# A change to a kernel

A Trainium2 kernel in raw Bass. Each change is traced through the code before it is run; then its result is given, and at the end why.

## The inputs

From the reference program:

~~~python
kernel_name = 'mk_adaln_d1_jaxref_r4_5ee368'
~~~

The reference program's inputs, by name, type and shape:

~~~text
L0_attn_x: float32 [4, 512, 512]
L0_attn_wq: float32 [512, 3072]
L0_attn_wkv_a: float32 [512, 192]
L0_attn_wkv_b: float32 [128, 4096]
L0_attn_wo: float32 [2048, 512]
L0_ffn_wa: float32 [512, 16]
L0_ffn_rg: float32 [16, 512, 256]
L0_ffn_rgb: float32 [16, 256]
L0_ffn_rw1: float32 [16, 512, 256]
L0_ffn_rb1: float32 [16, 256]
L0_ffn_rw2: float32 [16, 256, 512]
L0_ffn_rb2: float32 [16, 512]
L0_ffn_sg: float32 [2, 512, 256]
L0_ffn_sgb: float32 [2, 256]
L0_ffn_sw1: float32 [2, 512, 256]
L0_ffn_sb1: float32 [2, 256]
L0_ffn_sw2: float32 [2, 256, 512]
L0_ffn_sb2: float32 [2, 512]
L0_c: float32 [4, 512]
L0_wmod: float32 [512, 3072]
~~~

## The kernel

This version passes the check below. Parts that the changes do not touch are left out, as marked.

~~~python
from contextlib import ExitStack
import numpy as np
import concourse.bass as bass
from concourse import mybir
ALU = mybir.AluOpType
ACT = mybir.ActivationFunctionType
AX = mybir.AxisListType
F32 = mybir.dt.float32
F32R = mybir.dt.float32r
BF16 = mybir.dt.bfloat16
I32 = mybir.dt.int32
U32 = mybir.dt.uint32
B, S, D = 4, 512, 512
H, NOPE, ROPE, VD, LORA = 16, 128, 64, 128, 128
E, SH, F = 16, 2, 256
# ... lines 16 to 18 left out
TB = S // P
NT = B * TB
# ... lines 21 to 25 left out
TOP = 2
PB = P
NBLK = (B * S * TOP - E) // PB + E
# ... lines 29 to 39 left out
class Kernel:
    def __init__(self, nc, ctx, ins, out):
# ... lines 42 to 58 left out
        self.xs_d = d("xs_d", [NBLK * PB, D], F32)
        self.y_d = d("y_d", [NBLK * PB, D], F32)
# ... lines 61 to 80 left out
class Front:
# ... lines 82 to 93 left out
    def stats(self, nc, dve, b, x, seen):
# ... lines 95 to 105 left out
        nc.vector.tensor_scalar(self.ve[:, :], self.mv[:, :, 1], EPS, None, ALU.add).then_inc(self.var_ok, 1)
    def norm(self, nc, dve, b, x):
        dve.wait_ge(self.rstd_ok, b + 1)
        for t in range(TB):
            m = nc.vector.tensor_scalar(x[:, t], x[:, t], self.mv[:, t, 0:1], self.rs[:, t:t + 1], ALU.subtract, ALU.mult)
# ... lines 111 to 114 left out
class Batch:
# ... lines 116 to 135 left out
    def raw(self, sp, b, e, q, shared):
        g_, w_, d_ = ("sg", "sw1", "sw2") if shared else ("rg", "rw1", "rw2")
# ... lines 138 to 166 left out
def stage_front(K, N, X, A, W, modcol):
# ... lines 168 to 180 left out
    with ExitStack() as ctx:
# ... lines 182 to 190 left out
        hf = N.acc[:, 0:2]
        cf = N.acc[:, 2]
        kr = N.acc[:, 3]
        qc = N.t[:, :, :].rearrange("p (a b) n -> p a b n", a=2)
        qr = N.h[:, :, :].rearrange("p (a b) n -> p a b n", a=2)
        tab = N.rows
        cs, csg = N.t[0:B, 0], N.t[0:B, 1]
        maskf = N.acc[:, 3, 0:P]
# ... lines 199 to 228 left out
        def sync(sp):
# ... lines 230 to 282 left out
            sp.dma_start(N.rows[:, :, :], K.ins["c_rope"].rearrange("a p n -> p a n")).then_inc(t_in, 16)
# ... lines 284 to 329 left out
        def gpsimd(pool):
            def add(b, g):
                pool.wait_ge(q_rd, b * NG + g + 3)
                nc.gpsimd.tensor_tensor(qr[:, g % 2, 0], qc[:, 0, 0], qc[:, 1, 1], ALU.subtract)
                nc.gpsimd.tensor_tensor(qr[:, g % 2, 1], qc[:, 0, 1], qc[:, 1, 0], ALU.add).then_inc(rot, 1)
# ... lines 335 to 345 left out
            for b in range(B):
                for g in range(NG):
                    add(b, g)
# ... lines 349 to 439 left out
        def vector(dve):
# ... lines 441 to 448 left out
            def h_whole_low(b, c):
                v = b % 2
                dve.wait_ge(h_hi, b * DC + c + 1)
                nc.vector.tensor_scalar(hf[:, c % 2], px[:, c % 2], mc[:, v, 1, c:c + 1], mc[:, v, 0, c:c + 1],
                                        ALU.mult, ALU.add).then_inc(h_full, 1)
# ... lines 454 to 461 left out
            def mod_row(v):
# ... lines 463 to 466 left out
                if v == 4:
                    nc.vector.tensor_scalar(m, pr, 1.0, None, ALU.add).then_inc(mod_ev, 1)
# ... lines 469 to 471 left out
                if v in (2, 5):
                    ch.after(nc.vector.tensor_scalar(W.msgn[:, :], m, 0.0, 2.0, ALU.is_ge, ALU.mult))
                    ch.after(nc.vector.tensor_scalar(W.msgn[:, :], W.msgn[:, :], -1.0, None, ALU.add))
                    ch.after(nc.vector.tensor_tensor(m, m, W.msgn[:, :], ALU.mult))
                    ch.after(nc.vector.tensor_scalar(m, m, 0.25, None, ALU.max))
                    ch.after(nc.vector.tensor_tensor(m, m, W.msgn[:, :], ALU.mult))
# ... lines 478 to 481 left out
            def rope_key(b):
                dve.wait_ge(cp, b * 2 + 2)
                dve.wait_ge(rot, b * NG + 1)
                nc.vector.tensor_tensor(qc[:, 0, 0], pc[:, 1], tab[:, 2], ALU.mult)
                nc.vector.tensor_tensor(qc[ROPE:P, 1, 0], pc[0:ROPE, 1], tab[0:ROPE, 3], ALU.mult)
                nc.vector.tensor_tensor(qc[0:ROPE, 1, 0], pc[ROPE:P, 1], tab[ROPE:P, 3], ALU.mult).then_inc(k_rd, 1)
                dve.wait_ge(k_rd, b + 2)
                nc.vector.tensor_tensor(kr, qc[:, 0, 0], qc[:, 1, 0], ALU.add).then_inc(k_rot, 1)
# ... lines 490 to 496 left out
            def rotate(b, g):
# ... lines 498 to 500 left out
                for k in range(2):
                    m = nc.vector.tensor_tensor(qc[:, k], src, tab[:, k:k + 1].broadcast_to([P, 2, S]), ALU.mult)
# ... lines 503 to 507 left out
            nc.vector.tensor_tensor(csg, csg, cs, ALU.mult).then_inc(silu, 1)
# ... lines 509 to 523 left out
            nc.vector.tensor_scalar(W.mrow[:, 1], pm[0:B], 1.0, None, ALU.add).then_inc(row_ok, 1)
# ... lines 525 to 672 left out
class SecondNorm:
    def __init__(self, K, ctx):
        self.K = K
        sb = lambda n, s, d: K.sb(n, s, d, ctx)
        self.acc = sb("n_acc", [P, TB, D], F32)
# ... lines 678 to 680 left out
        self.rows = sb("n_rows", [P, 4, D], F32)
# ... lines 682 to 692 left out
    def prepare(self, pool):
# ... lines 694 to 696 left out
        nc.gpsimd.memset(self.acc[:, :, :], 0.0).then_inc(self.acc_used, 1)
# ... lines 698 to 701 left out
        self.chain.after(nc.gpsimd.tensor_tensor(self.b2[:, :], self.t[:, 0], self.t[:, 1], ALU.add))
    def load(self, pool, b):
        K = self.K
        pool.dma_start(self.x[:, :, :], K.ins["L0_attn_x"][b].rearrange("(t p) n -> p t n", p=P)).then_inc(self.loaded, 16)
        pool.dma_start(self.rows[:, :, :].rearrange("p v n -> p (v n)"),
                       K.mod_d[b:b + 1, 2 * D:6 * D].broadcast_to([P, 4 * D])).then_inc(self.loaded, 16)
    def steps(self, pool, b, n, base, freed=None, ready=None, held=None):
# ... lines 709 to 711 left out
        size = 1 if freed is None else TB
        def tiles(out, a, b_, op, sem, size=size):
            for i in range(0, TB, size):
                ins = tt(out[:, i:i + size], a[:, i:i + size], b_(i), op)
                if sem is ch.sem:
                    ins.then_inc(sem, 1)
                    ch.n += 1
            if sem is ch.sem:
# ... lines 720 to 722 left out
        row = lambda v, n=size: lambda i: self.rows[:, v:v + 1].broadcast_to([P, n, D])
        tile_of = lambda src, n=size: lambda i: src[:, i:i + n]
        tiles(t, self.acc, row(0), ALU.mult, ch.sem)
        if freed is None:
            nc.gpsimd.memset(self.acc[:, :, :], 0.0).then_inc(self.acc_used, 1)
        else:
            pool.sem_inc(freed, 1)
        tiles(x, t, tile_of(x), ALU.add, self.x1_ok)
        pool.wait_ge(self.var_ok, n + 1)
        ch.after(tt(self.rs[:, :], self.ve[:, :], self.half[:, :], ALU.pow))
        if held is not None:
            pool.wait_ge(*held)
        for i in range(TB):
            nc.gpsimd.tensor_scalar(self.h[:, i], self.x[:, i], self.mv[:, i, 0:1], self.rs[:, i:i + 1],
                                    ALU.subtract, ALU.mult).then_inc(ch.sem, 1)
            ch.n += 1
        pool.wait_ge(ch.sem, ch.base + ch.n)
        tiles(h, h, row(2), ALU.mult, ch.sem)
        tiles(h, h, row(1), ALU.add, ch.sem)
        if ready is None:
# ... lines 743 to 745 left out
        tiles(t, h, lambda i: self.b2[:, :].unsqueeze(1).broadcast_to([P, 1, D]), ALU.add, ch.sem, 1)
        tiles(t, t, row(3, 1), ALU.mult, ch.sem, 1)
        tiles(base, x, tile_of(t, 1), ALU.add, ch.sem, 1)
# ... lines 749 to 752 left out
    def stats(self, dve, n, fresh=True):
# ... lines 754 to 762 left out
        nc.vector.tensor_scalar(self.ve[:, :], self.mv[:, :, 1], EPS, None, ALU.add).then_inc(self.var_ok, 1)
def stage_attention(K, N, X, A, front, rotated, mask_z):
    nc = K.nc
    front_sync, front_gpsimd, front_scalar, front_vector, front_tensor, last_query, last_rows = front
    PAIRS = H // 2
# ... lines 768 to 772 left out
    with ExitStack() as ctx:
# ... lines 774 to 785 left out
        acc = N.acc
# ... lines 787 to 811 left out
        rest = [(B * PAIRS - 2, 2), (B * PAIRS - 2, 3)] + [(B * PAIRS - 1, t) for t in range(TB)]
# ... lines 813 to 849 left out
        with nc.Block() as block:
            @block.sync
            def _(sp):
                load_w = lambda g, u: A.load_w(sp, g, u)
                load_q = lambda g, u: A.load_q(sp, g, u)
                raw = lambda b, e, q, shared: A.raw(sp, b, e, q, shared)
# ... lines 856 to 920 left out
            def _(pool):
# ... lines 922 to 943 left out
                for r in range(0, NBLK, TB):
                    n = min(TB, NBLK - r)
                    pool.wait_ge(pv, 4 + r // TB)
                    pool.dma_start(K.xs_d[r * P:(r + n) * P].rearrange("(t p) n -> p t n", p=P), N.h[:, 0:n]).then_inc(N.xs_zero, 16)
                pool.wait_ge(N.xs_zero, 16 * (-(-NBLK // TB)))
# ... lines 949 to 972 left out
            def _(act):
# ... lines 974 to 990 left out
                def p_high(g):
                    for k, (src, dst, _) in enumerate(groups):
                        act.wait_ge(pt, g * 3 + k + 1)
                        nc.scalar.activation(pT[:, 0, dst], src, ACT.Copy).then_inc(p_hi, 1)
# ... lines 995 to 1024 left out
            def _(dve):
# ... lines 1026 to 1034 left out
                def softmax(g, between):
                    for i in range(TB):
# ... lines 1037 to 1039 left out
                        nc.vector.tensor_tensor_reduce(out=pr[i], in0=score[i][:, 0:w], in1=mask[:, S - w:S], scale=-1.0,
                                                       scalar=3e38, op0=ALU.add, op1=ALU.min,
# ... lines 1042 to 1045 left out
                def q_low(g):
                    dve.wait_ge(q_hi, g + 1)
                    nc.vector.scalar_tensor_tensor(out=qT[:, 1], in0=psX[:, :], scalar=SCALE, in1=qT[:, 0].bitcast(F32),
                                                   op0=ALU.mult, op1=ALU.subtract).then_inc(q_lo, 1)
# ... lines 1050 to 1052 left out
                def p_low(g):
                    for k, (src, dst, _) in enumerate(groups):
                        dve.wait_ge(p_hi, g * 3 + k + 1)
                        nc.vector.tensor_tensor(pT[:, 1, dst], src, pT[:, 0, dst].bitcast(F32), ALU.subtract).then_inc(p_lo, 1)
# ... lines 1057 to 1059 left out
                def add_out(n, t, src=psZ[:, :]):
# ... lines 1061 to 1064 left out
                    nc.vector.tensor_tensor(acc[:, t], src, acc[:, t], ALU.add).then_inc(ac, 1)
                def pair(n, v, early, last, phase, norm):
                    for u in range(2):
# ... lines 1068 to 1083 left out
                        if norm is not None:
# ... lines 1085 to 1090 left out
                for i, (n, t) in enumerate(rest):
                    add_out(n, t, ends[i % 2])
            @block.tensor
            def _(pe):
# ... lines 1095 to 1128 left out
                def transposes(g):
                    pe.wait_ge(nr, g * 4 + 4)
                    for k, (dst, _, parts) in enumerate(groups):
                        for j, o in parts:
                            for i in range(j, TB):
                                m = nc.tensor.transpose(dst[:, o + (i - j) * P:o + (i - j + 1) * P],
                                                        pr[i][:, j * P:(j + 1) * P], K.ident[:, :])
                        m.then_inc(pt, 1)
                def output(n, v, t, dst=psZ[:, :], ahead=0):
# ... lines 1138 to 1141 left out
                    split3(nc, dst, [(oT[:, v * 2 + u, 0, q], oT[:, v * 2 + u, 1, q], mh[:, v, u, 0], mh[:, v, u, 1])
# ... lines 1143 to 1167 left out
                for i, (n, t) in enumerate(rest):
                    output(n, n % 2, t, ends[i % 2], 1 if i else 0)
def stage_ffn(K, N, w1):
    nc = K.nc
    NU = SH * FC
    LAST = B - 1
    RS = 3
    XS = 4
    NA = 8
    NS = E + E * E + NBLK + P
    JL = NBLK // XS
    with ExitStack() as ctx:
        sb = lambda n, s, d, c=ctx: K.sb(n, s, d, c)
        w2 = sb("s_w2", [P, SH, FC, 2, D], F32R)
        ring1 = sb("s_ring1", [P, B, DC, 2, S], F32R)
        ring2 = sb("s_ring2", [P, RS, FC, 2, D], F32R)
        hT = ring1
        yT = ring2[:, 1:RS].rearrange("p r f s n -> p (r f) s n")
        got = ring1[:, 0:RS].rearrange("p r c s n -> p (r c s) n").bitcast(F32)
        ys = sb("s_y", [P, 2, D], F32)
        gbr = sb("s_gb", [P, D], F32)
        with ExitStack() as own:
            lt = sb("s_lt", [2 * E, S], F32, own)
        oh = sb("s_oh", [P, XS, P], F32R)
        with ExitStack() as own:
            hx = sb("s_hx", [P, 2, TB, D], F32, own)
        with ExitStack() as own:
            xT = sb("s_xT", [P, 2, 2, DC, PB], F32R, own)
            eT = sb("s_eT", [P, 2, 2, FC, PB], F32R, own)
            bs = sb("s_bs", [P, 2, 2 * F], F32R, own)
        at = sb("s_at", [P, NA, D], F32)
        bst = lt[0:2 * SH, 0:F]
        bT = sb("s_bT", [P, FC, 2 * SH], F32)
        waf = sb("s_waf", [P, DC, E], F32)
        wa = sb("s_wa", [P, DC, P], F32R)
        two = sb("s_two", [2 * E, E], F32)
        wt = sb("s_wt", [P, TOP, NT], F32)
        pos = sb("s_pos", [P, TOP, NT], I32)
        be1, slot = sb("s_be1", [P, NBLK], I32), sb("s_slot", [P, NBLK], I32)
        lead = sb("s_lead", [P, E], I32)
        sel = sb("s_sel", [P, NBLK], F32)
        row = sb("s_row", [P, 2], F32)
        tri, ones = sb("s_tri", [P, P], BF16), sb("s_ones", [P, P], BF16)
        mb = sb("s_mb", [P, NT, E], BF16)
        m1, m2, mt = sb("s_m1", [P, NT], F32), sb("s_m2", [P, NT], F32), sb("s_mt", [P, NT], F32)
        cnti = sb("s_cnti", [P, 2, E], I32)
        nb, first, base = sb("s_nb", [P, E], F32), sb("s_first", [P, E], F32), sb("s_base", [P, E], F32)
        bef = sb("s_bef", [P, 2, NBLK], F32)
        bt = N.acc
        small = N.rows[:, 0, 0:NS]
        trif = N.rows[:, 1, 0:P]
        braw = N.rows[0:48, 2:4]
        xg = N.rows
        free = N.t[:, :, :].rearrange("p t n -> p (t n)")
        wide = lambda n: free[:, n * NT * E:(n + 1) * NT * E].rearrange("p (t e) -> p t e", e=E)
        af, oh1, oh2, t1, rank = (wide(n) for n in range(5))
        tt = free[:, 5 * NT * E:5 * NT * E + E * E].rearrange("p (e f) -> p e f", f=E)
        cmp = free[:, 0:NBLK * E].rearrange("p (k e) -> p k e", e=E)
        yo = N.t[:, 0:2]
        y2 = N.t[:, 3].rearrange("p (u f) -> p u f", u=2)
        rev = small[:, 0:E]
# ... lines 1229 to 1236 stand in the diff
        px = K.ps("s_px", [P, S], F32, ctx)
        pl = K.ps("s_pl", [P, S], F32, ctx)
        pr, pn = pl[:, 0:NT * E], pl[:, NT * E:NT * E + E]
        py = pl[:, 0:FC * PB]
        pgf = pg[:, :, :, :].rearrange("p a b n -> p (a b) n")
        sem = lambda n: K.sem("s_" + n)
        many = lambda n, c: [K.sem(f"s_{n}{i}") for i in range(c)]
        hx_in, sw1_in, sw2_in, wa_in = many("hx_in", 2), [K.shared_in, sem("sw1_in1")], many("sw2_in", SH), sem("wa_in")
        gb_in, bt_in, bt_out, c_in, br_in = sem("gb_in"), sem("bt_in"), sem("bt_out"), sem("c_in"), sem("br_in")
        h3_ok, acc_free, base3 = sem("h3_ok"), sem("acc_free"), sem("base3")
        bias_t, bias_ok, wa_hi, wa_ok = sem("bias_t"), sem("bias_ok"), sem("wa_hi"), sem("wa_ok")
        x_t, h_hi, h_lo = sem("x_t"), sem("h_hi"), sem("h_lo")
        lg, lt_ok, lg_t, wa_zero = sem("lg"), sem("lt_ok"), sem("lg_t"), sem("wa_zero")
        gate, up, ge, y_ok, y_hi, y_lo = sem("gate"), sem("up"), sem("ge"), sem("y_ok"), sem("y_hi"), sem("y_lo")
        sh_o, so_ok, base_ok = sem("sh_o"), sem("so_ok"), sem("base_ok")
        dch, sig, mb_ok, ranks, zero = sem("dch"), sem("sig"), sem("mb_ok"), sem("ranks"), sem("zero")
        pos_ok, tab_ok = sem("pos_ok"), sem("tab_ok")
        xs_out = many("xs_out", B)
        pre1_in, pre2_in, rw1_in, rw2_in = many("pre1_in", RS), many("pre2_in", RS), many("rw1_in", RS), many("rw2_in", RS)
        landed1, landed2 = sem("landed1"), sem("landed2")
        x_in, tr, x_hi, x_lo = many("x_in", XS), sem("tr"), sem("x_hi"), sem("x_lo")
        bs_zero, bs_hi, bs_ok, oh_ok = sem("bs_zero"), sem("bs_hi"), sem("bs_ok"), sem("oh_ok")
        fo, eg, em, et, e_hi, e_lo = sem("fo"), sem("eg"), sem("em"), sem("et"), sem("e_hi"), sem("e_lo")
        step_e, step_p = sem("step_e"), sem("step_p")
        oo, yo_ok, y_out = sem("oo"), sem("yo_ok"), many("y_out", 2)
        r_in, s_in, g4_in = many("r_in", NT), many("s_in", LAST - 1), sem("g4_in")
        a_ok, cch, o_ok, o_out = sem("a_ok"), sem("cch"), sem("o_ok"), many("o_out", NA)
        N.sems("s_")
        turn = lambda c, b: b * DC + c
        spot = lambda c, b: po[:, 1] if b and c % 2 else (px[:, :] if b else pgf[:, c])
        def blocks(eng, step):
            for u in range(XS):
                step(0, u)
            with eng.Fori(1, JL - 1) as j:
                for u in range(XS):
                    step(j, u)
            for j in (JL - 1, JL):
                for u in range(XS):
                    if j * XS + u < NBLK:
                        step(j, u)
        def left(j, u, n):
            return not isinstance(j, int) or j * XS + u + n < NBLK
        def past(j, u, n):
            return not isinstance(j, int) or j * XS + u >= n
        tiles_m = [[], [0, 1], [2, 3], [4, 5]]
        tiles_t = [[6, 7], [8, 9], [10, 11], [12, 13]]
        tiles_e = [14, 15]
        with nc.Block() as block:
            @block.sync
            def _(sp):
                def rows(b, s):
                    sp.dma_start(hx[:, s], K.h2_d[b * S:(b + 1) * S].rearrange("(t p) n -> p t n", p=P)).then_inc(hx_in[s], 16)
                def weights(dst1, dst2, e, s1, s2):
                    if dst1 is not None:
                        sp.dma_start(dst1.rearrange("p c s n -> p (c s n)").bitcast(F32),
                                     K.w1s_d[e].rearrange("p c s n -> p (c s n)")).then_inc(s1, 16)
                    if dst2 is not None:
                        sp.dma_start(dst2.rearrange("p f s n -> p (f s n)").bitcast(F32),
                                     K.w2s_d[e].rearrange("p f s n -> p (f s n)")).then_inc(s2, 16)
                def sums(b):
                    sp.dma_start(bt[:, :, :], K.base_d[b].rearrange("t p n -> p t n")).then_inc(bt_in, 16)
                def gbs(b):
                    sp.dma_start(gbr[:, :], K.mod_d[b:b + 1, 5 * D:6 * D].broadcast_to([P, D])).then_inc(gb_in, 16)
                def keep(b):
                    sp.wait_ge(base_ok, b * TB + TB)
                    sp.dma_start(K.sum_d[b].rearrange("t p n -> p t n"), bt[:, :, :]).then_inc(bt_out, 16)
                def load_x(k, u):
                    sp.dma_start(xg[:, u], K.xs_d[bass.ds(k * PB, PB), :]).then_inc(x_in[u], 16)
                rows(1, 1)
# ... lines 1306 to 1308 left out
                rows(2, 0)
# ... lines 1310 to 1314 left out
                sums(0)
                sp.wait_ge(up, NU)
                weights(ring1[:, 0], ring2[:, 0], 0, pre1_in[0], pre2_in[0])
                sp.wait_ge(base3, 1)
                sp.dma_start(small, K.ins["c_small"].broadcast_to([P, NS])).then_inc(c_in, 16)
                sp.dma_start(row[:, 0:1], K.ins["c_row"]).then_inc(c_in, 16)
                sp.dma_start(trif, K.ins["c_const"][2]).then_inc(c_in, 16)
                for p in (0, 32):
                    for n, (name, o) in enumerate((("rgb", 0), ("rb1", F))):
                        sp.dma_start(braw[p:p + E, 0, o:o + F], K.ins["L0_ffn_" + name]).then_inc(br_in, 16)
                    sp.dma_start(braw[p:p + E, 1], K.ins["L0_ffn_rb2"]).then_inc(br_in, 16)
                keep(0)
                gbs(1)
                sp.wait_ge(bt_out, 16)
                sums(1)
                sp.wait_ge(up, 2 * NU)
                weights(ring1[:, 1], None, 1, pre1_in[1], None)
                sp.wait_ge(xs_out[2], 16 * TB * TOP)
                rows(0, 0)
                keep(1)
                gbs(2)
                sp.wait_ge(bt_out, 32)
                sums(2)
                sp.wait_ge(up, 3 * NU)
                weights(ring1[:, 2], None, 2, pre1_in[2], None)
                for b in range(B):
                    sp.wait_ge(xs_out[b], 16 * TB * TOP)
                sp.wait_ge(tab_ok, 1)
                load_x(0, 0)
                load_x(1, 1)
                sp.wait_ge(bs_ok, 1)
                load_x(2, 2)
                load_x(3, 3)
                for b in range(B):
                    sp.dma_start(gb4[:, b], K.mod_d[b:b + 1, 5 * D:6 * D].broadcast_to([P, D])).then_inc(g4_in, 16)
                sp.wait_ge(sh_o, LAST * TB)
                for e in (1, 2):
                    weights(None, ring2[:, e], e, None, pre2_in[e])
                def store(k, v):
                    sp.wait_ge(yo_ok, k + 1)
                    sp.dma_start(K.y_d[bass.ds(k * PB, PB), :], yo[:, v]).then_inc(y_out[v], 16)
                def step(j, u):
                    k = j * XS + u
                    if left(j, u, XS):
                        sp.wait_ge(tr, k + 1)
                        load_x(k + XS, u)
                    if past(j, u, 1):
                        store(k - 1, (u + 1) % 2)
# ... lines 1363 to 1375 stand in the diff
                for i in range(NA):
                    sp.wait_ge(o_out[i], 16 * (NT // NA))
            @block.gpsimd
            def _(pool):
                N.chain = Chain(pool, N.pch)
                nc.gpsimd.memset(ones[:, :], 1.0).then_inc(zero, 1)
                N.steps(pool, LAST, 0, N.x[:, :, :], acc_free, h3_ok, (x_t, DC))
                pool.sem_inc(base3, 1)
                def spread(b, src):
                    for t in range(TB):
                        for k in range(TOP):
                            n = b * TB + t
                            pool.indirect_dma_start(out=K.xs_d, out_offset=bass.IndirectOffsetOnAxis(ap=pos[:, k, n:n + 1], axis=0),
                                                    in_=src[:, t], in_offset=None).then_inc(xs_out[b], 16)
                pool.wait_ge(pos_ok, 1)
                pool.wait_ge(hx_in[0], 16)
                spread(2, hx[:, 0])
                pool.wait_ge(hx_in[1], 16)
                spread(1, hx[:, 1])
                spread(LAST, N.h)
                pool.wait_ge(hx_in[0], 32)
                spread(0, hx[:, 0])
                for e in range(RS):
                    pool.wait_ge(pre1_in[e], 16)
                    pool.sem_inc(landed1, 1)
                    pool.wait_ge(pre2_in[e], 16)
                    pool.sem_inc(landed2, 1)
                pool.wait_ge(tab_ok, 1)
                def expert(e, i, s):
                    pool.wait_ge(oo, pool.value_load(lead[0:1, bass.ds(e - 2, 1)], min_val=1, max_val=NBLK))
                    pool.sem_inc(step_p, 1)
                    pool.dma_start(ring1[:, s].rearrange("p c s n -> p (c s n)").bitcast(F32),
                                   K.w1s_d[bass.ds(e, 1)].rearrange("a p c s n -> (a p) (c s n)")).then_inc(rw1_in[s], 16)
                    pool.dma_start(ring2[:, s].rearrange("p f s n -> p (f s n)").bitcast(F32),
                                   K.w2s_d[bass.ds(e, 1)].rearrange("a p f s n -> (a p) (f s n)")).then_inc(rw2_in[s], 16)
                    pool.wait_ge(rw1_in[s], i * 16)
                    pool.sem_inc(landed1, 1)
                    pool.wait_ge(rw2_in[s], i * 16)
                    pool.sem_inc(landed2, 1)
                with pool.Fori(1, E // RS) as i:
                    for s in range(RS):
                        expert(i * RS + s, i, s)
                for e in range(E // RS * RS, E):
                    expert(e, e // RS, e % RS)
                for v in range(2):
                    pool.wait_ge(y_out[v], 16 * ((NBLK - v + 1) // 2) + 16)
                for i, t in enumerate(turns):
                    n = i % (RS * XS)
                    if i >= RS * XS:
                        pool.wait_ge(o_ok, i - RS * XS + 1)
                    if i >= AHEAD:
                        pool.wait_ge(r_in[turns[i - AHEAD]], 32)
                    for k in range(TOP):
                        pool.indirect_dma_start(out=got[:, n * TOP + k], out_offset=None, in_=K.y_d,
                                                in_offset=bass.IndirectOffsetOnAxis(ap=pos[:, k, t:t + 1], axis=0)
                                                ).then_inc(r_in[t], 16)
            @block.scalar
            def _(act):
# ... lines 1434 to 1436 left out
                def logits(b):
                    act.wait_ge(lg, b + 1)
                    src = px if b == LAST else po[:, 0]
                    nc.scalar.activation(lt[:, :], src[0:2 * E, :], ACT.Copy).then_inc(lt_ok, 1)
                def gelu(b, m):
# ... lines 1442 to 1445 left out
                    elif b:
                        act.wait_ge(base_ok, b * TB - 1 + m)
                    nc.scalar.activation(ys[:, m % 2], pg[:, m % 2, 0], ACT.Gelu, bias=bT[:, m % FC, m // FC:m // FC + 1]).then_inc(ge, 1)
                def y_high(b, m):
                    act.wait_ge(y_ok, b * NU + m + 1)
                    nc.scalar.activation(yT[:, m, 0], ys[:, m % 2], ACT.Copy).then_inc(y_hi, 1)
# ... lines 1452 to 1469 left out
                h_high(LAST, 0)
                h_high(LAST, 1)
                logits(2)
                y_high(0, 3)
                h_high(LAST, 2)
                h_high(LAST, 3)
                logits(LAST)
                act.wait_ge(lg_t, B)
                act.wait_ge(base3, 1)
                nc.scalar.activation(af, pl[:, 0:NT * E].rearrange("p (t e) -> p t e", e=E), ACT.Sigmoid).then_inc(sig, 1)
# ... lines 1480 to 1487 left out
                def x_high(k, u):
                    act.wait_ge(tr, k + 1)
                    nc.scalar.activation(xT[:, u % 2, 0], px[:, :].rearrange("p (c n) -> p c n", c=DC), ACT.Copy).then_inc(x_hi, 1)
# ... lines 1491 to 1498 left out
                x_high(0, 0)
                def step(j, u):
                    k = j * XS + u
                    if left(j, u, 1):
                        if past(j, u, 1):
                            act.wait_ge(fo, k)
                        x_high(k + 1, u + 1)
                    if past(j, u, 2):
                        act.wait_ge(oo, k - 1)
                    if left(j, u, 2):
                        one_hot(k + 2, (u + 2) % XS)
                    act.wait_ge(fo, k + 1)
                    nc.scalar.activation(y2[:, u % 2], pg[:, u % 2, 0, 0:F], ACT.Gelu).then_inc(eg, 1)
                    act.wait_ge(et, k + 1)
                    if not past(j, u, 1):
                        act.wait_ge(bs_ok, 1)
                    nc.scalar.activation(eT[:, u % 2, 0], py.rearrange("p (f n) -> p f n", f=FC), ACT.Copy).then_inc(e_hi, 1)
                blocks(act, step)
                def scaled(i):
                    t = turns[i]
                    act.wait_ge(r_in[t], 32)
                    if i >= NA:
                        act.wait_ge(o_out[i % NA], 16)
                    nc.scalar.activation(at[:, i % NA], got[:, i % (RS * XS) * TOP], ACT.Copy, scale=wt[:, 0, t:t + 1]).then_inc(a_ok, 1)
                act.wait_ge(oo, NBLK)
                for m in range(NU):
                    gelu(LAST, m)
                    y_high(LAST, m)
                    for t in tiles_m[m]:
                        scaled(t)
                for t in sum(tiles_t, []) + tiles_e:
                    scaled(t)
            @block.vector
            def _(dve):
                over = lambda a: a.unsqueeze(2).broadcast_to([P, NT, E])
                under = lambda a: a.unsqueeze(1).broadcast_to([P, NT, E])
                tt_, v = nc.vector.tensor_tensor, nc.vector
                ch = Chain(dve, dch)
                def h_low(b, c):
                    dve.wait_ge(h_hi, turn(c, b) + 1)
                    tt_(hT[:, b, c, 1], spot(c, b), hT[:, b, c, 0].bitcast(F32), ALU.subtract).then_inc(h_lo, 1)
                def times(b, m):
                    n = b * NU + m
                    dve.wait_ge(up, n + 1)
                    dve.wait_ge(ge, n + 1)
                    v.scalar_tensor_tensor(out=ys[:, m % 2], in0=pg[:, m % 2, 1], scalar=bT[:, m % FC, SH + m // FC:SH + m // FC + 1],
                                           in1=ys[:, m % 2], op0=ALU.add, op1=ALU.mult).then_inc(y_ok, 1)
                def y_low(b, m):
                    dve.wait_ge(y_hi, b * NU + m + 1)
# ... lines 1548 to 1564 stand in the diff
                        dve.wait_ge(sig, 1)
                        ch.after(v.tensor_copy(tri[:, :], trif))
                    ch.after(v.tensor_reduce(m[:, :], af, AX.X, ALU.max))
                    ch.after(tt_(t1, af, over(m[:, :]), ALU.is_equal))
                    ch.after(tt_(t1, t1, under(rev), ALU.mult))
                    ch.after(v.tensor_reduce(mt[:, :], t1, AX.X, ALU.max))
                    ch.after(tt_(hot, t1, over(mt[:, :]), ALU.is_equal))
                    if hot is oh1:
                        flat = lambda a: a.rearrange("p t e -> p (t e)")
                        ch.after(v.scalar_tensor_tensor(out=flat(af), in0=flat(hot), scalar=-2.0, in1=flat(af),
                                                        op0=ALU.mult, op1=ALU.add))
                    else:
                        tt_(mb[:, :, :], oh1, oh2, ALU.add).then_inc(mb_ok, 1)
                def bases():
                    dve.wait_ge(ranks, 1)
                    ch.after(v.tensor_scalar(cnti[:, 0], pn, 1.0, float(PB - 1), ALU.max, ALU.add))
                    ch.after(v.tensor_scalar(cnti[:, 1], cnti[:, 0], PB.bit_length() - 1, None, ALU.logical_shift_right))
                    ch.after(v.tensor_copy(nb[:, :], cnti[:, 1]))
                    ch.after(tt_(tt, before, nb[:, :].unsqueeze(1).broadcast_to([P, E, E]), ALU.mult))
                    ch.after(v.tensor_reduce(first[:, :], tt, AX.X, ALU.add))
                    ch.after(v.tensor_scalar(base[:, :], first[:, :], float(PB), None, ALU.mult))
                    ch.after(tt_(rank, pr.rearrange("p (t e) -> p t e", e=E), under(base[:, :]), ALU.add))
                def places():
                    for k, hot in enumerate((oh1, oh2)):
                        ch.after(tt_(t1, rank, hot, ALU.mult))
                        ch.after(v.tensor_reduce(mt[:, :], t1, AX.X, ALU.add))
                        ch.after(v.tensor_copy(pos[:, k], mt[:, :]))
                    dve.sem_inc(pos_ok, 1)
                def shares():
                    ch.after(tt_(mt[:, :], m1[:, :], m2[:, :], ALU.add))
                    ch.after(v.reciprocal(mt[:, :], mt[:, :]))
                    ch.after(tt_(wt[:, 0], m1[:, :], mt[:, :], ALU.mult))
                    ch.after(tt_(wt[:, 1], m2[:, :], mt[:, :], ALU.mult))
                    ch.after(v.tensor_copy(lead[:, :], first[:, :]))
                    ch.after(tt_(first[:, :], first[:, :], nb[:, :], ALU.add))
                    ch.after(tt_(cmp, first[:, :].unsqueeze(1).broadcast_to([P, NBLK, E]),
                                 blk.unsqueeze(2).broadcast_to([P, NBLK, E]), ALU.is_le))
                def tables():
                    ch.after(v.tensor_reduce(bef[:, 0], cmp, AX.X, ALU.add))
                    ch.after(v.tensor_reduce(bef[:, 1], cmp[:, :, RS - 1::RS], AX.X, ALU.add))
                    ch.after(v.tensor_scalar(bef[:, 0], bef[:, 0], float(E - 1), None, ALU.min))
                    ch.after(v.tensor_scalar(be1[:, :], bef[:, 0], 1.0, None, ALU.add))
                    ch.after(v.scalar_tensor_tensor(out=slot[:, :], in0=bef[:, 1], scalar=-float(RS), in1=bef[:, 0],
                                                    op0=ALU.mult, op1=ALU.add))
                    ch.after(v.tensor_scalar(row[:, 1:2], row[:, 0:1], -32.0, None, ALU.add))
                    ch.after(v.memset(sel[64:P], 0.0))
                    ch.after(v.tensor_scalar(sel[0:32], bef[0:32, 0], row[0:32, 0:1], None, ALU.is_equal))
                    ch.after(v.tensor_scalar(sel[32:64], bef[32:64, 0], row[32:64, 1:2], None, ALU.is_equal))
                    dve.sem_inc(tab_ok, 1)
                v.memset(wa[:, :, 2 * E:P].bitcast(U32), 0).then_inc(wa_zero, 1)
                tt_(two[:, :], K.ident[0:2 * E, 0:E], K.ident[0:2 * E, E:2 * E], ALU.add)
# ... lines 1616 to 1618 left out
                tt_(wa[:, :, E:2 * E], waf[:, :, :], wa[:, :, 0:E].bitcast(F32), ALU.subtract).then_inc(wa_ok, 1)
                dve.wait_ge(bias_t, 1)
                v.tensor_copy(bT[:, :, :], po[:, 0, 0:FC * 2 * SH].rearrange("p (f a) -> p f a", f=FC)).then_inc(bias_ok, 1)
# ... lines 1622 to 1632 left out
                h_low(LAST, 0)
                h_low(LAST, 1)
                times(0, 3)
                y_low(0, 3)
                h_low(LAST, 2)
                h_low(LAST, 3)
                for t in range(TB):
                    update(0, t)
# ... lines 1641 to 1643 left out
                        best(m2, oh2)
                for m in range(NU):
                    times(1, m)
                    y_low(1, m)
                    if m == 0:
                        bases()
                        places()
                    elif m == 2:
                        shares()
                    elif m == 3:
                        tables()
                for t in range(TB):
                    update(1, t)
                for m in range(NU):
                    times(2, m)
                    y_low(2, m)
                for b in range(B):
                    dve.wait_ge(xs_out[b], 16 * TB * TOP)
                v.memset(bs[:, :, :].bitcast(U32), 0).then_inc(bs_zero, 1)
                def x_low(k, u):
                    dve.wait_ge(x_hi, k + 1)
                    tt_(xT[:, u % 2, 1], px[:, :].rearrange("p (c n) -> p c n", c=DC), xT[:, u % 2, 0].bitcast(F32),
                        ALU.subtract).then_inc(x_lo, 1)
                def rows(k, j, u):
                    dve.wait_ge(oo, k + 1)
                    dve.wait_ge(y_out[u % 2], j)
                    v.tensor_copy(yo[:, u % 2], po[:, u % 2]).then_inc(yo_ok, 1)
                for t in range(TB):
                    update(2, t)
                    if t == 0:
                        dve.wait_ge(bs_hi, 1)
                        tt_(bs[32:32 + E].rearrange("p a n -> p (a n)"), braw[32:32 + E].rearrange("p a n -> p (a n)"),
                            eT[32:32 + E].rearrange("p u s f n -> p (u s f n)").bitcast(F32), ALU.subtract).then_inc(bs_ok, 1)
                    if t == 2:
                        x_low(0, 0)
                for u in range(2):
                    dve.sem_inc(y_out[u], 16)
                def step(j, u):
                    k = j * XS + u
                    if left(j, u, 1):
                        x_low(k + 1, u + 1)
                    dve.wait_ge(eg, k + 1)
                    tt_(y2[:, u % 2], pg[:, u % 2, 0, F:2 * F], y2[:, u % 2], ALU.mult).then_inc(em, 1)
                    if past(j, u, 1):
                        rows(k - 1, (j * 2 + (u - 1) // 2) * 16 + 16, u + 1)
                    dve.wait_ge(e_hi, k + 1)
                    tt_(eT[:, u % 2, 1], py.rearrange("p (f n) -> p f n", f=FC), eT[:, u % 2, 0].bitcast(F32),
                        ALU.subtract).then_inc(e_lo, 1)
# ... lines 1692 to 1704 stand in the diff
                    for k, i in enumerate(its):
                        b, t = turns[i] // TB, turns[i] % TB
                        dve.wait_ge(cch, n + len(its) + k + 1)
                        if b < LAST - 1:
                            dve.wait_ge(s_in[b], 16)
                        tt_(at[:, i % NA], at[:, i % NA], total[b][:, t], ALU.add).then_inc(o_ok, 1)
                    done[0] = n + 2 * len(its)
                dve.wait_ge(g4_in, 16 * B)
                for m in range(NU):
                    times(LAST, m)
# ... lines 1715 to 1723 stand in the diff
                    n = turn(c, b)
                    if n >= 6:
                        pe.wait_ge(h_lo, n - 1)
                    src = N.h if b in (0, LAST) else hx[:, b % 2]
                    for t in range(TB):
                        m = nc.tensor.transpose(spot(c, b)[:, t * P:(t + 1) * P], src[:, t, c * P:(c + 1) * P], K.ident[:, :])
                    m.then_inc(x_t, 1)
                def router(b):
                    pe.wait_ge(h_lo, turn(DC - 1, b) + 1)
                    if b:
                        pe.wait_ge(lt_ok, b)
                    dst = px[:, :] if b == LAST else po[:, 0]
                    for c in range(DC):
                        for s_ in range(2):
                            m = nc.tensor.matmul(dst, wa[:, c], hT[:, b, c, s_], start=c + s_ == 0, stop=c + s_ == DC)
                    m.then_inc(lg, 1)
                def by_token(b):
                    pe.wait_ge(lt_ok, b + 1)
                    for t in range(TB):
                        o = (b * TB + t) * E
                        m = nc.tensor.matmul(pl[:, o:o + E], lt[:, t * P:(t + 1) * P], two[:, :], start=True, stop=True)
                    m.then_inc(lg_t, 1)
                def first_(b, m, a, done):
                    n = b * NU + m
                    e, f = m // FC, m % FC
                    if a == 0 and n >= 2:
                        pe.wait_ge(y_ok, n - 1)
                    if b == 0:
                        pe.wait_ge(sw1_in[e], 16)
                        if m == 0:
                            pe.wait_ge(h_lo, DC)
                    o = slice(a * F + f * P, a * F + (f + 1) * P)
                    split3(nc, pg[:, m % 2, a], [(w1[:, e, c, 0, o], w1[:, e, c, 1, o], hT[:, b, c, 0], hT[:, b, c, 1])
                                                 for c in range(DC)]).then_inc(done, 1)
                def second(b, t):
                    i = b * TB + t
                    if i >= 2:
                        pe.wait_ge(so_ok, i - 1)
                    if i == 0:
                        pe.wait_ge(y_lo, NU)
                        for e in range(SH):
                            pe.wait_ge(sw2_in[e], 16)
                    q = slice(t * P, (t + 1) * P)
                    split3(nc, po[:, t % 2], [(yT[:, m, 0, q], yT[:, m, 1, q], w2[:, m // FC, m % FC, 0], w2[:, m // FC, m % FC, 1])
                                              for m in range(NU)]).then_inc(sh_o, 1)
                def part(b, t, ms):
                    for m in ms:
                        q = slice(t * P, (t + 1) * P)
                        o, y, w = po[:, t % 2], yT[:, m, :, q], w2[:, m // FC, m % FC]
# ... lines 1773 to 1776 left out
                def first_two(b):
                    if b == LAST:
                        pe.wait_ge(yo_ok, NBLK)
                    for t in range(2):
                        pe.wait_ge(so_ok, b * TB + t - 1)
# ... lines 1782 to 1785 left out
                    for t in range(2):
                        part(b, t, [NU - 1]).then_inc(sh_o, 1)
                def order():
# ... lines 1789 to 1791 left out
                    for t in range(NT - 1):
                        nc.tensor.matmul(pr[:, (t + 1) * E:].rearrange("p (t e) -> p t e", e=E), ones[:, :],
                                         mb[:, t:t + 1].broadcast_to([P, NT - 1 - t, E]), start=False, stop=t == NT - 2)
                    for t in range(NT):
                        r = nc.tensor.matmul(pn, ones[:, :], mb[:, t], start=t == 0, stop=t == NT - 1)
# ... lines 1797 to 1800 left out
                for m in range(2):
                    first_(0, m, 0, gate)
                    if m == 0:
                        pe.wait_ge(wa_in, 48)
                        for f in range(FC):
                            t = nc.tensor.transpose(po[:, 0, f * 2 * SH:(f + 1) * 2 * SH], bst[:, f * P:(f + 1) * P],
# ... lines 1807 to 1824 left out
                x_trans(LAST, 0)
                x_trans(LAST, 1)
                router(2)
                first_(0, 3, 1, up)
                x_trans(LAST, 2)
                x_trans(LAST, 3)
                by_token(2)
                second(0, 0)
                router(LAST)
                second(0, 1)
                by_token(LAST)
# ... lines 1836 to 1859 left out
                def gated(k, u, e, s):
# ... lines 1861 to 1864 left out
                    for c in range(DC):
                        nc.tensor.matmul(pg[:, u % 2, 0], xT[:, u % 2, 0, c], w(c, 0), start=c == 0, stop=False)
                        nc.tensor.matmul(pg[:, u % 2, 0], xT[:, u % 2, 0, c], w(c, 1), start=False, stop=False)
                        nc.tensor.matmul(pg[:, u % 2, 0], xT[:, u % 2, 1, c], w(c, 0), start=False, stop=False)
                        if c == 1 and k + 1 < NBLK:
                            ahead = expert(k + 1)
                        elif c == 2 and k + 1 < NBLK:
                            ahead = (ahead, place(k + 1))
                    pe.wait_ge(oh_ok, k + 1)
                    nc.tensor.matmul(pg[:, u % 2, 0], oh[:, u], bs[:, 0], start=False, stop=True).then_inc(fo, 1)
                    return ahead
                def out(k, u, e, s):
# ... lines 1877 to 1879 left out
                    for f in range(FC):
                        nc.tensor.matmul(po[:, u % 2], eT[:, u % 2, 0, f], w(f, 0), start=f == 0, stop=False)
                        nc.tensor.matmul(po[:, u % 2], eT[:, u % 2, 0, f], w(f, 1), start=False, stop=False)
                        nc.tensor.matmul(po[:, u % 2], eT[:, u % 2, 1, f], w(f, 0), start=False, stop=False)
                    nc.tensor.matmul(po[:, u % 2], oh[:, u], bs[:, 1], start=False, stop=True).then_inc(oo, 1)
                def step(k, e, s, old):
                    j, u = k // XS, k % XS
                    if k + 1 < NBLK:
# ... lines 1888 to 1891 left out
                    if k == 1:
                        pe.wait_ge(so_ok, LAST * TB)
# ... lines 1894 to 1910 left out
                pe.wait_ge(y_ok, LAST * NU)
                for k in range(NBLK):
                    ahead = step(k, *now, old)
                    now, old = ahead, now
                pe.wait_ge(yo_ok, NBLK - 2)
                out(NBLK - 1, (NBLK - 1) % XS, *old)
                for m in range(NU):
                    first_(LAST, m, 0, gate)
                    first_(LAST, m, 1, up)
                first_two(LAST)
                second(LAST, 2)
                second(LAST, 3)
def program(nc, ins, out):
    with ExitStack() as ctx:
        K = Kernel(nc, ctx, ins, out)
        K_N = ExitStack()
        with K_N:
            N = SecondNorm(K, K_N)
# ... lines 1929 to 1942 left out
def constants():
# ... lines 1944 to 1952 left out
    small = np.concatenate([E - np.arange(E), (f < e).ravel(), np.arange(NBLK), np.arange(P)]).astype(np.float32)[None, :]
# ... lines 1954 to 1968 left out
~~~

## The check

Each version is built for the chip and then run in the instruction-level simulator with its race detector on. The run must end, and the outputs must be finite and agree with the reference within bounds. A version can fail by a data race, a semaphore race, a deadlock, NaN or inf, wrong values, a read of memory that it has not written, or a refusal by the build. The simulator fills memory that was never written with NaN and refuses most reads of bytes that still belong to an earlier tile. The race detector takes semaphore waits and drains, with what follows from them, as order. Queue order serves between TensorE's matmuls and transposes, except in the row-tile case below; on another engine it does not order a compute instruction's write after an earlier compute instruction's read, whatever the distance. It also counts as data races, when nothing orders them, two engines on one PSUM bank and 32-partition quadrant, reads included; two matmuls from different row tiles of one tiling mode into one bank and quadrant; and two Pool instructions in which different Q7 cores both read or both write the same 16 partitions, the cores being counted from each operand's start partition. A wait on an engine's compute instruction covers its earlier compute instructions. Most reads of SBUF or PSUM bytes last written under another tensor's name are refused, padding included.

## Change 1, to the kernel above

~~~diff
--- before.py
+++ after.py
@@ -1229,8 +1229,12 @@
         before = small[:, E:E + E * E].rearrange("p (e f) -> p e f", f=E)
         blk = small[:, E + E * E:E + E * E + NBLK]
         gb4 = N.h
-        total = [N.rows, N.t, N.acc, N.x]
-        turns = [*range(2 * TB, LAST * TB), *range(2 * TB), *range(LAST * TB, NT)]
+        total = [N.rows, xT[:, :, :, :, :].rearrange("p u s c n -> p (u s) (c n)").bitcast(F32), N.acc, N.x]
+        rest = iter(range(2, 2 * TB))
+        turns = [*range(2 * TB, LAST * TB), 0, 1]
+        for t in range(TB):
+            turns += [LAST * TB + t, next(rest)]
+        turns += rest
         AHEAD = 3
         pg = K.ps("s_pg", [P, 2, 2, S], F32, ctx)
         po = K.ps("s_po", [P, 2, D], F32, ctx)
@@ -1363,13 +1367,13 @@
                 blocks(sp, step)
                 def load_sum(b):
                     sp.dma_start(total[b][:, :, :], K.sum_d[b].rearrange("t p n -> p t n")).then_inc(s_in[b], 16)
-                store(NBLK - 1, (NBLK - 1) % 2)
                 sp.wait_ge(tr, NBLK)
                 load_sum(0)
+                sp.wait_ge(fo, NBLK)
+                load_sum(1)
+                store(NBLK - 1, (NBLK - 1) % 2)
                 for v in range(2):
                     sp.wait_ge(y_out[v], 16 * ((NBLK - v + 1) // 2) + 16)
-                sp.wait_ge(r_in[turns[AHEAD - 1]], 32)
-                load_sum(1)
                 for i, t in enumerate(turns):
                     sp.wait_ge(o_ok, i + 1)
                     sp.dma_start(K.out[t // TB, (t % TB) * P:(t % TB + 1) * P, :], at[:, i % NA]).then_inc(o_out[i % NA], 16)
@@ -1548,17 +1552,13 @@
                     tt_(yT[:, m, 1], ys[:, m % 2], yT[:, m, 0].bitcast(F32), ALU.subtract).then_inc(y_lo, 1)
                 def update(b, t):
                     n = b * TB + t
-                    dst, gb = (bt[:, t], gbr[:, :]) if b < LAST else (N.x[:, t], gb4[:, b])
                     if t == 0:
-                        if b < LAST:
-                            dve.wait_ge(bt_in, 16 * b + 16)
-                            dve.wait_ge(gb_in, 16 * b + 16)
-                        else:
-                            dve.wait_ge(g4_in, 16 * B)
+                        dve.wait_ge(bt_in, 16 * b + 16)
+                        dve.wait_ge(gb_in, 16 * b + 16)
                     dve.wait_ge(sh_o, n + 1)
-                    tt_(ys[:, t % 2], po[:, t % 2], gb, ALU.mult).then_inc(so_ok, 1)
+                    tt_(ys[:, t % 2], po[:, t % 2], gbr[:, :], ALU.mult).then_inc(so_ok, 1)
                     dve.wait_ge(so_ok, n + 1)
-                    tt_(dst, dst, ys[:, t % 2], ALU.add).then_inc(base_ok, 1)
+                    tt_(bt[:, t], bt[:, t], ys[:, t % 2], ALU.add).then_inc(base_ok, 1)
                 def best(m, hot):
                     if hot is oh1:
                         dve.wait_ge(c_in, 48)
@@ -1692,13 +1692,19 @@
                 blocks(dve, step)
                 rows(NBLK - 1, (NBLK - 1) // 2 * 16 + 16, NBLK - 1)
                 done = [0]
-                def combine(its):
+                def combine(its, shared=None):
                     n = done[0]
                     for i in its:
                         t = turns[i]
                         dve.wait_ge(a_ok, i + 1)
                         v.scalar_tensor_tensor(out=at[:, i % NA], in0=got[:, i % (RS * XS) * TOP + 1], scalar=wt[:, 1, t:t + 1],
                                                in1=at[:, i % NA], op0=ALU.mult, op1=ALU.add).then_inc(cch, 1)
+                    if shared is not None:
+                        a, q = at[:, its[0] % NA], LAST * TB + shared + 1
+                        dve.wait_ge(sh_o, q)
+                        dve.wait_ge(cch, n + 1)
+                        tt_(a, po[:, shared % 2], a, ALU.add).then_inc(so_ok, 1)
+                        dve.wait_ge(so_ok, q)
                     for k, i in enumerate(its):
                         dve.wait_ge(cch, n + k + 1)
                         tt_(at[:, i % NA], at[:, i % NA], gb4[:, turns[i] // TB], ALU.mult).then_inc(cch, 1)
@@ -1715,9 +1721,9 @@
                     y_low(LAST, m)
                     combine(tiles_m[m])
                 for t in range(TB):
-                    update(LAST, t)
-                    combine(tiles_t[t])
-                combine(tiles_e)
+                    combine(tiles_t[t], t)
+                for i in tiles_e:
+                    combine([i])
             @block.tensor
             def _(pe):
                 def x_trans(b, c):
~~~

### Trace

1. The diff, hunk by hunk.
   - `total[1]` moves from `N.t` to a float32 view of `xT`. `turns` becomes an interleaved list.
   - The sync tail issues `load_sum(0)`, then `load_sum(1)` behind `fo >= NBLK`, and only then the last `store`. The wait on `r_in[turns[AHEAD - 1]]` goes.
   - `update` loses its `LAST` branch: `N.x`, `gb4`, and the `g4_in` wait inside it.
   - `combine` gains `shared`, which adds `po[:, shared % 2]` into one `at` slot and increments `so_ok`.
   - The vector tail calls `combine(tiles_t[t], t)`, then single combines for 14 and 15.

2. Constants. `NBLK = (4096 - 16) // 128 + 16 = 31 + 16 = 47`. TB = 4, NT = 16, LAST = 3. `turns` comes out as 8, 9, 10, 11, 0, 1, 12, 2, 13, 3, 14, 4, 15, 5, 6, 7: sixteen distinct tiles. After the loop takes 2, 3, 4, 5 from `rest`, `turns += rest` adds 6 and 7. Nothing is missing or repeated.

3. Does each `shared` meet the right tile? `tiles_t[0] = [6, 7]` gives tiles 12 and 2, so its[0] is batch 3, t = 0. `[8, 9]` gives 13 and 3, `[10, 11]` gives 14 and 4, `[12, 13]` gives 15 and 5. So its[0] is 12 + shared in all four, matching `po[:, shared % 2]`. The algebra is (routed + shared) * gb + base, where `total[3] = N.x` is the base. It agrees with the old result.

4. Could the counts in `combine` stall? For shared = 0, q = 13. `first_two(LAST)` asks `so_ok` for 11 and 12, which batches 0 to 2 supply. `second(LAST, 2)` has i = 14 and asks for 13, which shared = 0 supplies; i = 15 asks for 14, supplied by shared = 1. The first `scalar_tensor_tensor` is covered by `cch >= n + 1`, and the multiply follows `wait_ge(so_ok, q)`. `cch` grows by two per item, as `done[0]` counts. The add reads one PSUM operand and one SBUF operand, which VectorE may do. No stall here.

5. Does the removed `update(LAST, t)` starve a `base_ok` wait? The visible one on ScalarE is `act.wait_ge(base_ok, b * TB - 1 + m)`, that is 11 + m for b = 3. Its guarding branch is left out. Earlier batches bring `base_ok` to 12, and the old `update(LAST)` came after all four `times(LAST, m)`, so the old code could not have supplied a larger value before those gelus either. The removal changes nothing for them. The `g4_in` wait still stands before `times(LAST, m)`.

6. Can the sync reordering hang? `fo` reaches 47 with the last gated matmul, which does not need the store of block 46. `store(46)` waits for `yo_ok >= 47`. Its `rows` call waits for `y_out` of an earlier block, whose store was already issued in the blocks. The order makes progress.

7. Are the readers of `xT` finished when `load_sum(1)` begins? The bias matmul ending `gated(k)` increments `fo`, and all `xT` matmuls of that block precede it on TensorE. At `fo >= 47` all are complete, so the old contents are dead. The shape also fits: u·s = 4 rows and c·n = 4·128 = 512 give [P, 4, 512], 8192 bytes per partition, exactly `xT`. `load_sum(1)` reads `sum_d[1]`, and `keep(1)` wrote it early under `bt_out`; `sp.wait_ge(bt_out, 32)` covers it.

8. Who else owns those bytes from then on? `xT`, `eT` and `bs` are allocated inside `with ExitStack() as own:`, which closes before `at = sb("s_at", [P, NA, D], F32)`. Sizes are xT 2·2·4·128·4 = 8192, eT 2·2·2·128·4 = 4096 and bs 2·512·4 = 4096, together 16384 bytes. `at` takes 8·512·4 = 16384 bytes. Freed on leaving the context, the space is handed to `at`, just as `lt` gives its 2 KiB to `oh`, and `hx` (2·4·512·4 = 16384) to the three before. So `at[:, 0]` to `at[:, 3]` lie on `xT`, and `total[1]` is the same 8 KiB as these four slots. The old `total[1] = N.t` lay outside `at`.

9. Is the DMA into `total[1]` ordered against the first write of `at[:, 0]`? The DMA increments only `s_in[1]`. Its sole waiter is DVE, `if b < LAST - 1: dve.wait_ge(s_in[b], 16)`, reached for batch 1 first at i = 11 (tile 4). ScalarE writes `at[:, 0]` in `scaled(0)` after `act.wait_ge(oo, NBLK)` and `act.wait_ge(r_in[8], 32)`; for i < 8 there is no `o_out` wait. `r_in[8]` follows the pool's `y_out` waits. Those cover the last `y_d` store, which is issued after `load_sum(1)`. The Trainium skill's page on DMA says two DMAs are not ordered even on one queue, and that only the full completion semaphore shows that data has landed. So no wait on `s_in[1]` stands between the DMA write and the ScalarE write of `at[:, 0]`, and likewise slots 1 to 3.

10. What if the DMA did land first? `scaled(0..3)` then overwrite the batch 1 sums. At i = 11 DVE reads `total[1][:, 0]`, which is `at[:, 0]`, holding results of i = 0 or i = 8. That would be a read of bytes last written under `at`'s name, or wrong sums. It lies well after the first `at` writes, and so is met later than the pair of step 9.

11. Remaining places. `load_sum(0)` into `N.rows` still waits for `tr >= 47`, after the last transpose has read `xg`. Dropping the `r_in` wait goes with leaving `N.t`, so it exposes nothing. Gathers with i >= 12 wait for `o_ok >= i - 11`, supplied in order of i.

12. The forecast rests on the overlap of `xT` and `at`. The pair with no wait on `s_in[1]` between, the `s_in[1]` DMA write against ScalarE's write of `at[:, 0]`, precedes the foreign-name read at i = 11. A data race is expected as the first failure, with the refused read as the next candidate.

Verdict before the run: it fails with a data race (chance of passing: 4 in 100).

### Result

The version read memory that it had not written, or went out of bounds.

~~~text
RuntimeError: Attempt to read data for sbuf tensor s_xT (id: 66) accessed memory that's potentially conflicting with
  - s_at (line 63, 
~~~

## Trying a fix

Step 8 found the overlap and step 10 the refused read: `s_xT` (id 66) is read through `total[1]` over `s_at` (line 63; message cut there). A repair needs 8192 bytes outside `at`; `ring2[:, 0]` has them once `oo` reaches `NBLK`, still before the last store.

~~~diff
--- before.py
+++ after.py
@@ -1230,5 +1230,5 @@
         blk = small[:, E + E * E:E + E * E + NBLK]
         gb4 = N.h
-        total = [N.rows, xT[:, :, :, :, :].rearrange("p u s c n -> p (u s) (c n)").bitcast(F32), N.acc, N.x]
+        total = [N.rows, ring2[:, 0].rearrange("p f s n -> p (f s) n").bitcast(F32), N.acc, N.x]
         rest = iter(range(2, 2 * TB))
         turns = [*range(2 * TB, LAST * TB), 0, 1]
@@ -1370,5 +1370,5 @@
                 sp.wait_ge(tr, NBLK)
                 load_sum(0)
-                sp.wait_ge(fo, NBLK)
+                sp.wait_ge(oo, NBLK)
                 load_sum(1)
                 store(NBLK - 1, (NBLK - 1) % 2)
~~~

`ring2[:, 0]` is [P, 4, 512] in float32, and `yT` starts at slot 1, so neither `at` nor the last shared batch touches it. `oo >= 47` ends all weight reads. The risk is the order of expert 15's weight DMA into slot 0 before the load: likely covered by a TensorE wait on `landed2` in a left-out line. No space is added and the `s_in` count stays. The new `combine` order may still hide a fault. Chance of passing: 84 in 100.

The patched version passed the check.

The run confirms the overlap as the fault and the move to `ring2[:, 0]` as a cure; the patched version was not run on a chip. The forecast's "ends all weight reads" is false: `w1` and `w2` are read later for batch LAST, and only the expert reads have ended. Its `landed2` order is a guess at left-out lines. Given up is the earlier start at `fo`: the load now also waits for the last block's output matmuls.

## Why change 1 failed

A tensor may still be used after its allocation scope has closed and its bytes have gone to a later tensor, as `xT` is in the kernel before the change; the check refuses most reads under one name of bytes last written under the other. Before the change `total[1]` was `N.t`, outside `at`, loaded after the `y_out` waits.

By the code a chip would be harmed too: the batch 1 sums loaded into `total[1]` are overwritten. Not run.

The trace in hindsight. The forecast named the wrong kind of failure, although the overlap was found. Step 12 ranked the pair of step 9, `load_sum(1)` against `scaled`, above the foreign-name read because it is met earlier in the program. It took the lack of a wait on `s_in[1]` for a missing order. The run reported the refused read. Step 10 had derived that failure without needing a race: even with the DMA landed first, the read is refused by the check's own text. For the pair of step 9 only DVE waits on `s_in[1]`, but ScalarE's write comes behind the full `y_out` count of a later store on the same queue, and no run shows a race reported. The patched version does not have that pair, as its load goes to `ring2[:, 0]`, apart from `at`.

Step 10 is also loose in saying "i = 0 or i = 8". DVE finishes `combine(tiles_t[1], 1)`, items 8 and 9, before item 11, so slot 0 holds item 8's result. The byte sums of step 8 and the counts of step 4 recount correctly.

To carry over. When a change keeps a view of a tensor from a closed allocation scope alive, find which later tensor takes its bytes and follow each write under that name up to the last read of the view. If such a read is refused even when no unordered pair falls the wrong way, weigh it at least as heavily as an unordered pair on the same bytes.
